# A change to a kernel

A Trainium2 kernel in raw Bass. Each change is traced through the code before it is run; then its result is given, and at the end why.

## The inputs

The reference program's inputs, by name, type and shape:

~~~text
x: float32 [100000, 128]
src: int32 [50000]
dst: int32 [50000]
edge_attr_16: float32 [50000, 16]
edge_weight: float32 [50000]
L0_gnn_lin_w: float32 [3, 128, 128]
L0_gnn_edge_w1: float32 [3, 16, 128]
L0_gnn_edge_b1: float32 [3, 128]
L0_gnn_edge_w2: float32 [3, 128, 128]
L0_gnn_edge_b2: float32 [3, 128]
L0_gnn_bias: float32 [3, 128]
L0_gnn_ln_w: float32 [3, 128]
L0_gnn_ln_b: float32 [3, 128]
L1_gnn_W: float32 [128, 128]
~~~

## The kernel

This version passes the check below. Parts that the changes do not touch are left out, as marked.

~~~python
import concourse.bass as bass
from concourse import mybir
from contextlib import ExitStack
N = 100000
E = 50000
D = 128
DE = 16
LAYERS = 3
P = 128
GT = 4
GROUPS = -(-E // (P * GT))
ITERS = GROUPS // 2
TILES = GROUPS * GT
EP = TILES * P
GE = GT * P
DUMP = N + 1
ROWS_OUT = DUMP + GE
SKIP = 2 * N
LN_EPS = 1e-5
FAR = 2.0 * EP
XP, CHUNKS = 125, GROUPS + 2
CR = N // (XP * CHUNKS)
assert XP * CHUNKS * CR == N
CW = CR * D
TQ = TILES // GT
STAGED_BEFORE = GROUPS * (2 + LAYERS) + 1
class Count:
    def __init__(self, sem, per=1, credit=None):
        self.sem, self.per = sem, per
        self.credit = 2 * per if credit is None else credit
    def done(self, n, k=None):
        return n * self.per + (self.credit + (self.per if k is None else k))
    def free(self, n):
        return n * self.per + (self.credit - self.per)
def gnn(nc, t):
    f32, i32 = mybir.dt.float32, mybir.dt.int32
    ALU, ACT = mybir.AluOpType, mybir.ActivationFunctionType
    ctx = ExitStack()
    with ctx:
        def sb(name, shape, dt=f32):
            return ctx.enter_context(nc.sbuf_tensor(name, shape, dt))
        def ps(name):
            return ctx.enter_context(nc.psum_tensor(name, [P, GE], f32))
        def sem(name):
            return ctx.enter_context(nc.semaphore(name))
# ... lines 46 to 74 left out
        src_a = sb("src_a", [P, TILES], i32)
# ... lines 76 to 89 left out
        before = sb("before", [P, GT * GE])
# ... lines 91 to 104 left out
        stage_idx = sb("stage_idx", [P, 2 * GT], i32)
        stage_idx2 = sb("stage_idx2", [P, 2 * GT], i32)
        stage_idx3 = sb("stage_idx3", [P, 2 * GT], i32)
        stage_row = sb("stage_row", [P, 2 * 2 * GT])
# ... lines 109 to 131 left out
        def sums(q, b, rows=P):
            return psU[q][b % 2][0:rows, (b // 2) * P:(b // 2 + 1) * P]
        def dram(name, shape, dt=f32):
            return nc.dram_tensor(name, shape, dt, kind="Internal").ap()
        node_tab = dram("node_tab", (N, 2))
# ... lines 137 to 165 left out
        own_in = [sem("own_in0"), sem("own_in1")]
        own_kept = Count(sem("own_kept"))
# ... lines 168 to 173 left out
        staged = sem("staged")
# ... lines 175 to 201 left out
        y_ready = Count(sem("y_ready"))
        act_done = Count(sem("act_done"))
        h_ready = Count(sem("h_ready"))
        x1_ready = Count(sem("x1_ready"))
# ... lines 206 to 213 left out
        eqs_ready = Count(sem("eqs_ready"))
        M_done = Count(sem("M_done"))
        m_ready = Count(sem("m_ready"))
        C_done = Count(sem("C_done"))
        c_ready = Count(sem("c_ready"))
        def G(l, i, q):
            return i * 2 + (GROUPS * l + q)
        def cut(buf, q, b, w=P):
            return buf[:, (q * GT + b) * w:(q * GT + b + 1) * w]
        def part(buf, q, w=GE):
            return buf[:, q * w:(q + 1) * w]
        def shift(i, q, d):
            if isinstance(i, int) and not 0 <= i * 2 + q + d < GROUPS:
                return None
            return i + (q + d) // 2, (q + d) % 2
        def bodies(engine, body):
            for i in range(-2, 1):
                body(i, None)
            with engine.Fori(1, ITERS - 2) as i:
                body(i, 1)
            for i in range(ITERS - 2, ITERS + 1):
                body(i, None)
        block = ctx.enter_context(nc.Block())
        @block.sync
        def _(sp):
            def load(dst, src):
                sp.dma_start(dst, src).then_inc(loaded, 16)
            load(dst_b[:, :], t["dst_b"])
            load(dst_b_prev[:, :], t["dst_b_prev"])
            load(dst_b_next[:, :], t["dst_b_next"])
            for k in range(3):
                load(pos_b[:, k * TILES:(k + 1) * TILES], t["pos_b"][k])
            load(ident[:, :], t["ident"])
            load(src_a[:, :], t["src_a"])
            load(dst_a[:, :], t["dst_a"])
            load(dst_a_prev[:, :], t["dst_a_prev"])
            load(dump_a[:, :], t["dump_a"])
            load(ew_a[:, :], t["ew_a"])
            load(before[:, :], t["before"])
            load(lin_w[:, :].rearrange("p (l d) -> p l d", l=LAYERS), t["lin_w"].rearrange("l p d -> p l d"))
            load(edge_w2[:, :].rearrange("p (l d) -> p l d", l=LAYERS), t["edge_w2"].rearrange("l p d -> p l d"))
# ... lines 255 to 257 left out
            load(ln_b[:, :], t["ln_b"].rearrange("(o l) d -> o (l d)", o=1).broadcast_to([P, LAYERS * D]))
            with nc.allow_non_contiguous_dma(reason="six columns"):
                load(ln_cols[:, 0:LAYERS], t["ln_w"].rearrange("l d -> d l"))
                load(ln_cols[:, LAYERS:2 * LAYERS], t["ln_b"].rearrange("l d -> d l"))
# ... lines 262 to 289 left out
            def load_x(c, q):
                sp.dma_start(part(xin, q, CW)[0:XP, :], xv[:, bass.ds(c * CW, CW)]).then_inc(x_in[q], 16)
            def store_based(c, q):
                sp.dma_start(ov[:, bass.ds(c * CW, CW)], part(xout, q, CW)[0:XP, :]).then_inc(base_out[q], 16)
            for q in range(2):
                load_x(q, q)
            with sp.Fori(0, ITERS) as i:
                for q in range(2):
# ... lines 298 to 300 left out
                    store_based(n, q)
                    sp.wait_ge(dup_done.sem, dup_done.free(n))
                    sp.dma_start(part(rows_src, q), t["src_row"][0:1, bass.ds(n * GE, GE)]
                                 .broadcast_to([P, GE])).then_inc(dup_rows[q], 16)
# ... lines 305 to 313 left out
            def load_attr(l, i, q):
                sp.wait_ge(R_done.sem, R_done.free(G(l, i, q)))
                sp.dma_start(part(attr, q), attr_d[:, bass.ds(i * (-2 * GE) + (GROUPS - 1 - q) * GE, GE)]
                             ).then_inc(attr_in[q], 16)
            def load_rows(l, i, q):
                at = i * (-2 * GE) + (GROUPS - 1 - q) * GE
                n = G(l, i, q)
                sp.wait_ge(eq_ready.sem, eq_ready.free(n))
                sp.dma_start(part(rows, q), t["dst_row"][0:1, bass.ds(at, GE)]
                             .broadcast_to([P, GE])).then_inc(rows_in[q], 16)
                sp.wait_ge(U_done.sem, U_done.free(n))
                sp.dma_start(part(rank3, q), rank3_d[:, bass.ds(at, GE)]).then_inc(rank3_in[q], 16)
            def x_dst_rows(i, q):
                return x_dst.rearrange("(c p) d -> p c d", p=P)[
                    :, bass.ds(i * (-2 * GT) + (GROUPS - 1 - q) * GT, GT), :]
            def x_dst_set(q):
                return part(xd, q).rearrange("p (b d) -> p b d", b=GT)
            def keep_x_dst(l, i, q):
                if l == LAYERS - 2:
                    sp.wait_ge(xd_in[q], i * (16 * GT) + 16 * GT)
                    sp.dma_start(x_dst_rows(i, q), x_dst_set(q)).then_inc(xd_stored[q], 16)
            def get_x_dst(l, i, q):
                if l == LAYERS - 1:
                    sp.wait_ge(x1_ready.sem, x1_ready.free(i * 2 + q))
                    sp.dma_start(x_dst_set(q), x_dst_rows(i, q)).then_inc(xd_loaded[q], 16)
            for l in range(LAYERS):
# ... lines 340 to 372 left out
            with sp.Fori(0, ITERS) as i:
                for q in range(2):
                    n = i * 2 + q
                    at = n * GE
                    sp.wait_ge(eqs_ready.sem, eqs_ready.free(n))
                    sp.wait_ge(M_done.sem, M_done.free(n))
                    sp.dma_start(part(rows, q), t["dst_row"][0:1, bass.ds(at, GE)]
                                 .broadcast_to([P, GE])).then_inc(v_loaded[q], 16)
# ... lines 381 to 386 left out
        def _(pool):
            steps = [0]
            def hold(s, value):
                if isinstance(value, int):
                    pool.wait_ge(s, value)
                    return
                r = pool.to_reg(value)
                pool.wait_ge(credits_, 1)
                pool.wait_ge(s, r)
            def peeled(body):
                body(0, True)
                with pool.Fori(1, ITERS) as i:
                    body(i, False)
            pool.memset(zeros[:, :], 0.0).then_inc(zeroed, 1)
            pool.memset(gat[:, :], 0.0)
            pool.memset(xd[:, :], 0.0)
            pool.memset(stage_row[:, :], 0.0)
            pool.memset(own[:, :], 0.0)
            pool.memset(carry[0:1, :], 0.0).then_inc(pool_step, 1)
            node_bound = pool.to_reg(N - 1)
            tab_bound = pool.to_reg(EP)
            out_bound = pool.to_reg(ROWS_OUT - 1)
# ... lines 409 to 412 left out
            def fill_node_tab(i, first):
                for q in range(2):
                    if not first:
                        hold(tab_free[q], i * (16 * GT))
                    pool.tensor_copy(part(stage_idx, q, GT), node_idx_b[:, bass.ds((i * 2 + q) * GT, GT)])
                    pool.tensor_copy(part(stage_row, q, 2 * GT),
                                     node_row_b[:, bass.ds((i * 2 + q) * (2 * GT), 2 * GT)]).then_inc(staged, 1)
                    hold(staged, i * 2 + (q + 1))
                    for b in range(GT):
                        pool.indirect_dma_start(
                            node_tab[:, :], bass.IndirectOffsetOnAxis(ap=cut(stage_idx, q, b, 1), axis=0),
                            cut(stage_row, q, b, 2), None, bounds_check=node_bound,
                            oob_is_err=False).then_inc(tab_free[q], 16)
            peeled(fill_node_tab)
            for q in range(2):
                pool.wait_ge(tab_free[q], 16 * GT * ITERS)
            pool.tensor_copy(part(stage_idx2, 0, GT), src_a[:, (GROUPS - 1) * GT:GROUPS * GT]).then_inc(staged, 1)
            hold(staged, 2 * ITERS + 1)
            steps[0] = 2 * ITERS + 1
            def fetch_own(q):
                for b in range(GT):
                    pool.indirect_dma_start(
                        cut(stage_row, q, b, 2), None, node_tab[:, :],
                        bass.IndirectOffsetOnAxis(ap=cut(stage_idx2, q, b, 1), axis=0),
                        bounds_check=node_bound, oob_is_err=False).then_inc(own_in[q], 16)
            fetch_own(0)
            for l in range(LAYERS):
                last = l == LAYERS - 1
                if l:
                    pool.wait_ge(srcs_ready, 1)
                    for q in range(2):
                        pool.wait_ge(stored[q], 16 + 16 * ITERS * l)
                if last:
                    for q in range(2):
                        pool.wait_ge(base_out[q], 16 * (CHUNKS // 2))
                    pool.wait_ge(edge_stored, 16 * 8)
                idx = src_a if l == 0 else src_row_idx
                table, bound = (t["x"], node_bound) if l == 0 else (h_tab[l - 1], tab_bound)
                def at(i, q):
                    return bass.ds(i * (-2 * GT) + (GROUPS - 1 - q) * GT, GT)
                def fetch(i, q, value):
                    read = T_done if l else g_ready
                    hold(read.sem, read.free(G(l, i, q)))
                    nx = shift(i, q, 1)
                    if l == 0 and nx:
                        hold(own_kept.sem, own_kept.free(nx[0] * 2 + nx[1]))
                        pool.tensor_copy(part(stage_idx2, nx[1], GT), src_a[:, at(*nx)])
                    if l == LAYERS - 2:
                        if shift(i, q, -2):
                            hold(xd_stored[q], i * 16)
                        pool.tensor_copy(part(stage_idx2, q, GT), dst_a[:, at(i, q)])
                    pool.tensor_copy(part(stage_idx, q, GT), idx[:, at(i, q)]).then_inc(staged, 1)
                    hold(staged, value)
                    for b in reversed(range(GT)):
                        pool.indirect_dma_start(
                            cut(gat, q, b), None, table[:, :],
                            bass.IndirectOffsetOnAxis(ap=cut(stage_idx, q, b, 1), axis=0),
                            bounds_check=bound, oob_is_err=False).then_inc(gathered[q], 16)
                    if l == 0 and nx:
                        fetch_own(nx[1])
                    if l == LAYERS - 2:
                        for b in range(GT):
                            pool.indirect_dma_start(
                                cut(xd, q, b), None, t["x"][:, :],
                                bass.IndirectOffsetOnAxis(ap=cut(stage_idx2, q, b, 1), axis=0),
                                bounds_check=node_bound, oob_is_err=False).then_inc(xd_in[q], 16)
                def send_x1(i, q, value):
                    hold(x1_ready.sem, x1_ready.done(i * 2 + q))
                    pool.tensor_copy(part(stage_idx3, q, GT), x1_idx[:, at(i, q)]).then_inc(staged, 1)
                    hold(staged, value)
                    for b in range(GT):
                        pool.indirect_dma_start(
                            out[:, :], bass.IndirectOffsetOnAxis(ap=cut(stage_idx3, q, b, 1), axis=0),
                            cut(x1, q, b), None, bounds_check=node_bound,
                            oob_is_err=False).then_inc(x1_out[q], 16)
                if not last:
                    for q in range(2):
                        fetch(0, q, steps[0] + q + 1)
                    with pool.Fori(1, ITERS - 1) as i:
                        for q in range(2):
                            fetch(i, q, i * 2 + (steps[0] + q + 1))
                    for q in range(2):
                        fetch(ITERS - 1, q, steps[0] + GROUPS - 1 + q)
                    steps[0] += GROUPS
                    continue
                for n in range(5):
                    fetch(n // 2, n % 2, steps[0] + n + 1)
                fetch(2, 1, steps[0] + 6)
                send_x1(0, 0, steps[0] + 7)
                steps[0] += 7
                with pool.Fori(3, ITERS) as i:
                    value = i * 4 + (steps[0] - 12)
                    fetch(i, 0, value + 1)
                    send_x1(i - 3, 1, value + 2)
# ... lines 507 to 516 left out
            for j in range(GT):
                pool.indirect_dma_start(
                    first_v[:, j * D:(j + 1) * D], None, v_tab[:, :],
                    bass.IndirectOffsetOnAxis(ap=first_idx[:, j:j + 1], axis=0),
                    bounds_check=tab_bound, oob_is_err=False).then_inc(firsts_in, 16)
            assert steps[0] == STAGED_BEFORE, steps[0]
            def stage_add(n, q):
                pool.tensor_copy(part(stage_idx, q, GT), add_idx[:, bass.ds(n * GT, GT)]).then_inc(staged, 1)
            def add_message(i, q, next_too=True):
                n = i * 2 + q
# ... lines 527 to 530 left out
                for b in range(GT):
                    pool.indirect_dma_start(
                        out[:, :], bass.IndirectOffsetOnAxis(ap=cut(stage_idx, q, b, 1), axis=0),
                        cut(ho, q, b), None, bounds_check=out_bound,
                        oob_is_err=True, compute_op=ALU.add).then_inc(added, 16)
                if next_too:
                    stage_add(n + 1, 1 - q)
# ... lines 538 to 544 left out
            add_message(ITERS - 1, 1, False)
            pool.wait_ge(added, 16 * GT * GROUPS)
        @block.vector
        def _(dve):
            v = nc.vector
            chain = [0]
            def link(ins):
                chain[0] += 1
                ins.then_inc(dve_step, 1)
                dve.wait_ge(dve_step, chain[0])
            for c in (sum_var, sum_root, row_var, row_root, own_kept, x_based, dup_done, normed, g_ready, T_done, hT_ready, R_done, rT_ready,
                      Z_done, zr_ready, z_ready, eq_ready, U_done, carried, stat_done, U_free, y_ready, act_done, h_ready,
# ... lines 557 to 630 left out
            def add_base(q):
                xi, xo = (part(buf, q, CW)[0:XP, :].rearrange("p (r d) -> p r d", d=D) for buf in (xin, xout))
                bb = base[0:XP, :].rearrange("p (o d) -> p o d", o=1).broadcast_to([XP, CR, D])
                v.tensor_tensor(xo, xi, bb, ALU.add).then_inc(x_based.sem, 1)
# ... lines 635 to 637 left out
            with dve.Fori(0, ITERS) as i:
                for q in range(2):
# ... lines 640 to 650 left out
                    add_base(q)
            dve.wait_ge(dup_done.sem, dup_done.done(GROUPS - 1))
            v.tensor_tensor(tmp_a[:, :], src_f[:, :], dump_a[:, :], ALU.subtract)
            link(v.tensor_scalar(earlier[:, :], earlier[:, :], 0.0, None, ALU.is_equal))
# ... lines 655 to 657 left out
            for l in range(LAYERS):
                first, last = l == 0, l == LAYERS - 1
                LW = slice(l * D, (l + 1) * D)
                K = (14, 8, 16)[l]
                turn = [None, 0, 0]
                def mark(ins):
                    if turn[0] is None:
                        chain[0] += 1
                        value = chain[0]
                    else:
                        turn[2] += 1
                        value = turn[0] * K + (chain[0] - turn[1] * K + turn[2])
                    ins.then_inc(dve_step, 1)
                    return value
                def after(value, alone=False):
                    settle(dve_step, value, alone)
                def step(ins, alone=False):
                    after(mark(ins), alone)
                def settle(s, value, alone=True):
                    if alone and not isinstance(value, int):
                        value = dve.to_reg(value)
                        dve.wait_ge(credits_, 1)
                    dve.wait_ge(s, value)
                def mvs(q):
                    return part(mv, q, 2 * GT).rearrange("p (b k) -> p b k", k=2)
                def scs(q):
                    return part(sc, q, 2 * GT).rearrange("p (b k) -> p b k", k=2)
                def scalars(i, q, c):
                    return cols[:, bass.ds(i * (-8 * GT) + (GROUPS - 1 - q) * (4 * GT), 4 * GT)].rearrange(
                        "p (b k) -> p b k", k=4)[:, :, c]
                def col(buf, q, b, c, w):
                    at = (q * GT + b) * w + c
                    return buf[:, at:at + 1]
                def row_stats(buf, q):
                    for b in range(GT):
                        ins = v.bn_stats(rstats[:, 6 * b:6 * b + 6], cut(buf, q, b))
                    return mark(ins)
                def row_vars(q, value):
                    after(value, alone=True)
                    r = part(rmv, q, 2 * GT).rearrange("p (b k) -> p b k", k=2)
                    for b in range(GT):
                        ins = v.bn_aggr(r[:, b, :], rstats[:, 6 * b:6 * b + 6])
                    ins.then_inc(row_var.sem, 1)
                def row_scales(q, at, done, extra):
                    r = part(rmv, q, 2 * GT).rearrange("p (b k) -> p b k", k=2)
                    s2 = part(rsc, q, 2 * GT).rearrange("p (b k) -> p b k", k=2)
                    dve.wait_ge(row_root.sem, row_root.done(at))
                    step(v.reciprocal(s2[:, :, 0], s2[:, :, 0]))
                    if extra is not None:
                        dve.wait_ge(own_in[q], extra)
                        own_dis = part(stage_row, q, 2 * GT).rearrange("p (b k) -> p b k", k=2)[:, :, 1]
                        step(v.tensor_tensor(s2[:, :, 0], s2[:, :, 0], own_dis, ALU.mult))
                    v.scalar_tensor_tensor(s2[:, :, 1], r[:, :, 0], -1.0, s2[:, :, 0],
                                           ALU.mult, ALU.mult).then_inc(done.sem, 1)
                def norm_stats(i, q):
                    dve.wait_ge(g_ready.sem, g_ready.free(G(l, i, q)))
                    dve.wait_ge(gathered[q], i * (16 * GT) + 16 * GT)
                    return row_stats(gat, q)
                def columns(i, q):
                    return mark(v.tensor_copy(part(stage_cols, q, 4 * GT),
                                              cols[:, bass.ds(i * (-8 * GT) + (GROUPS - 1 - q) * (4 * GT), 4 * GT)]))
                def equal(i, q, bs):
                    n = G(l, i, q)
                    if bs[0] == GT - 1:
                        dve.wait_ge(rows_in[q], i * 16 + (16 * (ITERS * l + 1)))
                        dve.wait_ge(U_done.sem, U_done.free(n))
                    for b in bs:
                        ins = v.tensor_scalar(cut(eq, q, b), cut(rows, q, b), col(stage_cols, q, b, 0, 4),
                                              None, ALU.is_equal)
                    if bs[-1] == 0:
                        ins.then_inc(eq_ready.sem, 1)
                def join(i, q):
                    n = G(l, i, q)
                    dve.wait_ge(zr_ready.sem, zr_ready.done(G(l - 1, i, q)))
                    for b in reversed(range(GT)):
                        zb = z[:, b * P:(b + 1) * P]
                        ins = v.scalar_tensor_tensor(cut(z2, q, b), psH[:, b * P:(b + 1) * P],
                                                     col(stage_cols, q, b, 3, 4), zb, ALU.mult, ALU.add)
                    ins.then_inc(z_ready.sem, 1)
                def take(i, q, s):
                    b = GT - 1 - s
                    dve.wait_ge(U_done.sem, U_done.done(G(l, i, q), s + 1))
                    v.tensor_copy(carry[0:1, LW], sums(q, b, 1)).then_inc(carried.sem, 1)
                    v.bn_stats(stats[:, 6 * b:6 * b + 6], sums(q, b)).then_inc(stat_done.sem, 1)
                def sum_vars(i, q):
                    n = G(l, i, q)
                    settle(stat_done.sem, stat_done.done(n))
                    for b in range(GT):
                        ins = v.bn_aggr(mvs(q)[:, b, :], stats[:, 6 * b:6 * b + 6])
                    step(ins)
                    dve.wait_ge(act_done.sem, act_done.free(n))
                    v.tensor_tensor(scs(q)[:, :, 0], mvs(q)[:, :, 1], scalars(i, q, 2), ALU.mult
                                    ).then_inc(sum_var.sem, 1)
                def scale1(i, q):
                    dve.wait_ge(sum_root.sem, sum_root.done(G(l, i, q)))
                    return mark(v.reciprocal(scs(q)[:, :, 0], scs(q)[:, :, 0]))
                def scale2(i, q):
                    return mark(v.tensor_tensor(scs(q)[:, :, 0], scs(q)[:, :, 0], scalars(i, q, 1), ALU.mult))
                def scale3(i, q):
                    v.scalar_tensor_tensor(scs(q)[:, :, 1], mvs(q)[:, :, 0], -1.0, scs(q)[:, :, 0],
                                           ALU.mult, ALU.mult).then_inc(y_ready.sem, 1)
                def centred(i, q):
                    for b in range(GT):
                        ins = v.scalar_tensor_tensor(cut(y, q, b), sums(q, b), col(mv, q, b, 0, 2),
                                                     ln_w[:, LW], ALU.subtract, ALU.mult)
                    ins.then_inc(U_free.sem, 1)
                def affine(i, q):
                    dve.wait_ge(U_free.sem, U_free.done(i * 2 + q))
                    for b in range(GT):
                        ins = v.scalar_tensor_tensor(cut(y, q, b), cut(y, q, b), col(sc, q, b, 0, 2),
                                                     ln_b[:, LW], ALU.mult, ALU.add)
                    return mark(ins)
                def make_x1(i, q):
                    dve.wait_ge(xd_loaded[q], i * 16 + 16)
                    if shift(i, q, -2):
                        dve.wait_ge(x1_out[q], i * (16 * GT))
                    dve.wait_ge(zz_ready.sem, zz_ready.free(i * 2 + q))
                    return mark(v.scalar_tensor_tensor(part(x1, q), part(y, q), 0.0, part(xd, q), ALU.max, ALU.add))
                def one(i, q):
                    this, before, nx, rows3 = (shift(i, q, d) for d in (0, -1, 1, 3))
                    rows3 = rows3 if first else None
                    if nx:
                        value = columns(*nx)
                    if before:
                        value = scale1(*before)
                    if this:
                        take(*this, 0)
                    if before or nx:
                        after(value)
                    if before:
                        value = scale2(*before)
                    if nx:
                        equal(*nx, (3, 2))
                    if before:
                        after(value)
                        if last:
                            centred(*before)
                        else:
                            scale3(*before)
                    if this:
                        take(*this, 1)
                    if nx:
                        equal(*nx, (1, 0))
                    if last and before:
                        y_value = affine(*before)
                    if this:
                        take(*this, 2)
                    if rows3:
                        r_value = norm_stats(*rows3)
                    if nx and not first:
                        join(*nx)
                    if last and before:
                        after(y_value)
                        x_value = make_x1(*before)
                    if this:
                        take(*this, 3)
                    if last and before:
                        after(x_value, alone=True)
                        r_value = row_stats(x1, before[1])
                    if this:
                        sum_vars(*this)
                    if rows3:
                        row_vars(rows3[1], r_value)
                        row_scales(rows3[1], G(l, *rows3), normed, rows3[0] * (16 * GT) + 16 * GT)
                    if last and before:
                        row_vars(before[1], r_value)
                        row_scales(before[1], before[0] * 2 + (GROUPS + before[1]), x1_ready, None)
                def body(i, lo):
                    turn[:] = [i, lo, 0] if lo is not None else [None, 0, 0]
                    for q in range(2):
                        one(i, q)
                    if lo is not None:
                        assert turn[2] == K, (l, turn[2])
                        chain[0] += K * (ITERS - 3)
                bodies(dve, body)
                if first:
                    dve.wait_ge(own_kept.sem, own_kept.done(GROUPS - 1))
                    ow = own[:, :].rearrange("p (c k) -> p c k", k=2)
                    link(v.tensor_copy(src_row_idx[:, :], ow[:, :, 0]))
                    link(v.tensor_copy(cc[:, :, 3], ow[:, :, 1]))
                    v.engine_nop().then_inc(srcs_ready, 1)
            start = chain[0]
            with dve.Fori(0, ITERS) as i:
                for q in range(2):
                    n = i * 2 + q
                    dve.wait_ge(m_ready.sem, m_ready.free(n))
                    v.tensor_copy(part(stage_cols, q, 4 * GT),
                                  cols_out[:, bass.ds(n * (4 * GT), 4 * GT)]).then_inc(dve_step, 1)
                    dve.wait_ge(dve_step, n + (start + 1))
                    dve.wait_ge(v_loaded[q], i * 48 + 48)
                    dve.wait_ge(C_done.sem, C_done.free(n))
                    for b in range(GT):
                        c0 = (q * GT + b) * 4
                        v.tensor_scalar(cut(eq, q, b), cut(rows, q, b), stage_cols[:, c0:c0 + 1],
                                        stage_cols[:, c0 + 1:c0 + 2], ALU.is_equal, ALU.mult)
                        ins = v.tensor_scalar(cut(same_src, q, b, GE), part(rows_src, q),
                                              stage_cols[:, c0 + 2:c0 + 3], None, ALU.is_equal)
                    ins.then_inc(eqs_ready.sem, 1)
        @block.scalar
        def _(act):
# ... lines 858 to 864 left out
            def roots(done, to, var, q):
                s = part(to, q, 2 * GT).rearrange("p (b k) -> p b k", k=2)[:, :, 0]
                a.activation(s, var, ACT.Sqrt, bias=eps[:, :]).then_inc(done.sem, 1)
            def second(buf, q, c):
                return part(buf, q, 2 * GT).rearrange("p (b k) -> p b k", k=2)[:, :, c]
            for l in range(LAYERS):
                first, last = l == 0, l == LAYERS - 1
                table = v_tab if last else h_tab[l]
                def norm_root(i, q):
                    act.wait_ge(row_var.sem, row_var.done(G(l, i, q)))
                    roots(row_root, rsc, second(rmv, q, 1), q)
                def norm(i, q):
                    act.wait_ge(normed.sem, normed.done(G(l, i, q)))
                    act.wait_ge(T_done.sem, T_done.free(G(l, i, q)))
                    for b in range(GT):
                        c = (q * GT + b) * 2
                        ins = a.activation(cut(x_normed, q, b), cut(gat, q, b), ACT.Relu,
                                           bias=rsc[:, c + 1:c + 2], scale=rsc[:, c:c + 1])
                    ins.then_inc(g_ready.sem, 1)
                    act.wait_ge(own_in[q], i * (16 * GT) + 16 * GT)
                    a.copy(own[:, bass.ds(i * (-4 * GT) + (GROUPS - 1 - q) * (2 * GT), 2 * GT)],
                           part(stage_row, q, 2 * GT)).then_inc(own_kept.sem, 1)
                def turned(i, q):
                    act.wait_ge(T_done.sem, T_done.done(G(l, i, q)))
                    if first:
                        a.copy(part(hT, q), psT[:, :]).then_inc(hT_ready.sem, 1)
                    else:
                        a.activation(part(hT, q), psT[:, :], ACT.Relu, bias=ln_cols[:, LAYERS + l - 1:LAYERS + l],
                                     scale=ln_cols[:, l - 1:l]).then_inc(hT_ready.sem, 1)
                def mlp(i, q):
                    act.wait_ge(R_done.sem, R_done.done(G(l, i, q)))
                    a.activation(part(rT, q), psR[:, :], ACT.Relu).then_inc(rT_ready.sem, 1)
                def keep_z(i, q):
                    n = G(l, i, q)
                    act.wait_ge(Z_done.sem, Z_done.done(n))
                    if first:
                        act.wait_ge(U_done.sem, U_done.free(n))
                        a.copy(part(z2, q), psZ[:, :]).then_inc(z_ready.sem, 1)
                    else:
                        act.wait_ge(z_ready.sem, z_ready.done(n) - 1)
                        a.copy(z[:, :], psZ[:, :]).then_inc(zr_ready.sem, 1)
                def store(i, q):
                    act.wait_ge(act_done.sem, act_done.done(G(l, i, q)))
                    act.dma_start(
                        table[1:EP + 1, :].rearrange("(c p) d -> p c d", p=P)[
                            :, bass.ds(i * (-2 * GT) + (GROUPS - 1 - q) * GT, GT), :],
                        part(ho, q).rearrange("p (b d) -> p b d", b=GT)).then_inc(stored[q], 16)
                def sum_roots(i, q):
                    act.wait_ge(sum_var.sem, sum_var.done(G(l, i, q)))
                    roots(sum_root, sc, second(sc, q, 0), q)
                def keep_normed(i, q):
                    act.wait_ge(y_ready.sem, y_ready.done(G(l, i, q)))
                    act.wait_ge(stored[q], i * 16 + (16 + 16 * ITERS * l))
                    for b in range(GT):
                        c = (q * GT + b) * 2
                        ins = a.activation(cut(ho, q, b), sums(q, b), ACT.Identity,
                                           bias=sc[:, c + 1:c + 2], scale=sc[:, c:c + 1])
                    ins.then_inc(act_done.sem, 1)
                    store(i, q)
                def x1_root(i, q):
                    act.wait_ge(row_var.sem, row_var.done(i * 2 + (GROUPS + q)))
                    roots(row_root, rsc, second(rmv, q, 1), q)
                def x1_norm(i, q):
                    act.wait_ge(x1_ready.sem, x1_ready.done(i * 2 + q))
                    act.wait_ge(T2_done.sem, T2_done.free(i * 2 + q))
                    for b in range(GT):
                        c = (q * GT + b) * 2
                        ins = a.activation(cut(zz, q, b), cut(x1, q, b), ACT.Relu,
                                           bias=rsc[:, c + 1:c + 2], scale=rsc[:, c:c + 1])
                    ins.then_inc(zz_ready.sem, 1)
                def turned_x1(i, q):
                    act.wait_ge(T2_done.sem, T2_done.done(i * 2 + q))
                    a.copy(zT[:, :], psT[:, :]).then_inc(zT_ready.sem, 1)
                def keep_v(i, q):
                    act.wait_ge(V_done.sem, V_done.done(i * 2 + q))
                    act.wait_ge(stored[q], i * 16 + (16 + 16 * ITERS * l))
                    a.copy(part(ho, q), psR[:, :]).then_inc(act_done.sem, 1)
                    store(i, q)
                def one(i, q):
                    this, before, before2, nx, nx2, rows3 = (shift(i, q, d) for d in (0, -1, -2, 1, 2, 3))
                    rows3 = rows3 if first else None
                    if before and not last:
                        keep_normed(*before)
                    if before2 and last:
                        turned_x1(*before2)
                    if nx:
                        keep_z(*nx)
                    if before2 and last:
                        keep_v(*before2)
                    if nx2:
                        turned(*nx2)
                        mlp(*nx2)
                    if this:
                        sum_roots(*this)
                    if rows3:
                        norm_root(*rows3)
                        norm(*rows3)
                    if last and before:
                        x1_root(*before)
                        x1_norm(*before)
                def body(i, lo):
                    for q in range(2):
                        one(i, q)
                bodies(act, body)
            for q in range(2):
                act.wait_ge(stored[q], 16 + 16 * ITERS * LAYERS)
            with act.Fori(0, ITERS) as i:
                for q in range(2):
                    n = i * 2 + q
                    act.wait_ge(M_done.sem, M_done.done(n))
                    for b in range(GT):
                        c = (q * GT + b) * 4 + 3
                        ins = a.activation(z[:, b * P:(b + 1) * P], psZ[:, b * P:(b + 1) * P], ACT.Copy,
                                           scale=stage_cols[:, c:c + 1])
                    ins.then_inc(m_ready.sem, 1)
                    act.wait_ge(C_done.sem, C_done.done(n))
                    act.wait_ge(staged, n + (STAGED_BEFORE + 1))
                    a.copy(part(ho, q), psT[:, :]).then_inc(c_ready.sem, 1)
        @block.tensor
        def _(pe):
            T = nc.tensor
# ... lines 986 to 999 left out
            for l in range(LAYERS):
                first, last = l == 0, l == LAYERS - 1
                LW = slice(l * D, (l + 1) * D)
                def turn(i, q):
                    n = G(l, i, q)
                    if first:
                        pe.wait_ge(g_ready.sem, g_ready.done(n))
                    else:
                        pe.wait_ge(gathered[q], i * (16 * GT) + (16 * GT * (ITERS * l + 1)))
                    pe.wait_ge(hT_ready.sem, hT_ready.done(n) - 1)
                    for b in range(GT):
                        ins = T.transpose(psT[:, b * P:(b + 1) * P], cut(x_normed if first else gat, q, b), ident[:, :])
                    ins.then_inc(T_done.sem, 1)
                def mlp(i, q):
                    n = G(l, i, q)
                    pe.wait_ge(rT_ready.sem, rT_ready.done(n) - 1)
                    held = i * 16 + (16 * (ITERS * l + 1))
                    held = held if isinstance(held, int) else pe.to_reg(held)
                    pe.wait_ge(credits_, 1)
                    pe.wait_ge(attr_in[q], held)
                    T.matmul(psR[:, :], edge_w1[:, LW], part(attr, q), start=True, stop=True).then_inc(R_done.sem, 1)
                def per_edge(i, q, bs):
                    n = G(l, i, q)
                    if bs[0] == GT - 1:
                        pe.wait_ge(hT_ready.sem, hT_ready.done(n))
                        pe.wait_ge(rT_ready.sem, rT_ready.done(n))
                        pe.wait_ge(z_ready.sem, z_ready.done(n) - 1)
                        if not first:
                            pe.wait_ge(zr_ready.sem, zr_ready.done(G(l - 1, i, q)) - 1)
                    for b in bs:
                        zb = psZ[:, b * P:(b + 1) * P]
                        hb = zb if first else psH[:, b * P:(b + 1) * P]
                        T.matmul(hb, cut(hT, q, b), lin_w[:, LW], start=True, stop=not first)
                        ins = T.matmul(zb, cut(rT, q, b), edge_w2[:, LW], start=not first, stop=True)
                    if bs[-1] == 0:
                        ins.then_inc(Z_done.sem, 1)
                def tile_sum(i, q, s):
                    n, b = G(l, i, q), GT - 1 - s
                    if s == 0:
                        pe.wait_ge(z_ready.sem, z_ready.done(n))
                        pe.wait_ge(eq_ready.sem, eq_ready.done(n))
                        pe.wait_ge(rank3_in[q], i * 16 + (16 * (ITERS * l + 1)))
                        if last:
                            pe.wait_ge(U_free.sem, U_free.free(i * 2 + q))
                        else:
                            pe.wait_ge(act_done.sem, act_done.free(n))
                    if s >= 2:
                        pe.wait_ge(stat_done.sem, stat_done.done(n, s - 1))
                    T.matmul(sums(q, b), cut(eq, q, b), cut(z2, q, b), start=True, stop=False)
                def tile_carry(i, q, s):
                    n, b = G(l, i, q), GT - 1 - s
                    value = carried.done(n, s)
                    value = value if isinstance(value, int) else pe.to_reg(value)
                    pe.wait_ge(credits_, 1)
                    pe.wait_ge(carried.sem, value)
                    T.matmul(sums(q, b), rank3[:, (q * GT + b) * P:(q * GT + b + 1) * P], carry[:, LW],
                             start=False, stop=True).then_inc(U_done.sem, 1)
                def turn_x1(i, q):
                    pe.wait_ge(zz_ready.sem, zz_ready.done(i * 2 + q))
                    for b in range(GT):
                        ins = T.transpose(psT[:, b * P:(b + 1) * P], cut(zz, q, b), ident[:, :])
                    ins.then_inc(T2_done.sem, 1)
                def make_v(i, q):
                    pe.wait_ge(zT_ready.sem, zT_ready.done(i * 2 + q))
                    pe.wait_ge(act_done.sem, act_done.done(G(l, i, q)) - 1)
                    for b in range(GT):
                        ins = T.matmul(psR[:, b * P:(b + 1) * P], zT[:, b * P:(b + 1) * P], out_w[:, :],
                                       start=True, stop=True)
                    ins.then_inc(V_done.sem, 1)
                def one(i, q):
                    this, before2, nx, nx2 = (shift(i, q, d) for d in (0, -2, 1, 2))
                    before2 = before2 if last else None
                    if this:
                        tile_sum(*this, 0)
                        tile_carry(*this, 0)
                        tile_sum(*this, 1)
                    if before2:
                        if nx:
                            pe.wait_ge(hT_ready.sem, hT_ready.done(G(l, *nx)))
                        turn_x1(*before2)
                    if nx:
                        per_edge(*nx, (3, 2))
                    if this:
                        tile_carry(*this, 1)
                        tile_sum(*this, 2)
                    if nx:
                        per_edge(*nx, (1, 0))
                    if before2:
                        make_v(*before2)
                    if this:
                        tile_carry(*this, 2)
                        tile_sum(*this, 3)
                    if nx2:
                        turn(*nx2)
                        if before2:
                            pe.wait_ge(act_done.sem, act_done.done(G(l, *before2)))
                        mlp(*nx2)
                    if this:
                        tile_carry(*this, 3)
                def body(i, lo):
                    for q in range(2):
                        one(i, q)
                bodies(pe, body)
            with pe.Fori(0, ITERS) as i:
                for q in range(2):
                    n = i * 2 + q
                    pe.wait_ge(v_loaded[q], i * 48 + 48)
                    pe.wait_ge(eqs_ready.sem, eqs_ready.done(n))
                    pe.wait_ge(m_ready.sem, m_ready.done(n) - 1)
                    for b in range(GT):
                        ins = T.matmul(psZ[:, b * P:(b + 1) * P], cut(eq, q, b), cut(v_in, q, b), start=True, stop=True)
                    ins.then_inc(M_done.sem, 1)
                    pe.wait_ge(m_ready.sem, m_ready.done(n))
                    pe.wait_ge(c_ready.sem, c_ready.done(n) - 1)
                    for b in range(GT):
                        for k in range(GT):
                            s0 = (q * GT + k) * GE + b * P
                            ins = T.matmul(psT[:, b * P:(b + 1) * P], same_src[:, s0:s0 + P],
                                           z[:, k * P:(k + 1) * P], start=(k == 0), stop=(k == GT - 1))
                    ins.then_inc(C_done.sem, 1)
def kernel(x, src, dst, edge_attr_16, edge_weight, L0_gnn_lin_w, L0_gnn_edge_w1, L0_gnn_edge_b1, L0_gnn_edge_w2,
           L0_gnn_edge_b2, L0_gnn_bias, L0_gnn_ln_w, L0_gnn_ln_b, L1_gnn_W):
    import numpy as np
    import concourse.bacc as bacc
    from concourse import mybir as mb
    from concourse.bass_utils import run_bass_kernel_spmd
    def padded(a, fill):
        return np.concatenate([a, np.full((EP - E,) + a.shape[1:], fill, a.dtype)])
    def lay_a(a):
        return np.ascontiguousarray(a.reshape(TILES, P).T)
    def lay_b(a):
        return np.ascontiguousarray(a.reshape(P, TILES))
# ... lines 1132 to 1134 left out
    prev, after = np.concatenate([none, dst_p[:-1]]), np.concatenate([dst_p[1:], none])
# ... lines 1136 to 1138 left out
    before = (c[None, None, :] < (c.reshape(GT, P).T)[:, :, None]).astype(np.float32).reshape(P, GT * GE)
    arrays = {
# ... lines 1141 to 1143 left out
        "dump_a": lay_a(np.tile(np.arange(GE, dtype=np.float32) + DUMP, GROUPS)),
# ... lines 1145 to 1156 left out
    t = {k: nc.dram_tensor(f"in_{k}", a.shape, mb.dt.from_np(a.dtype), kind="ExternalInput").ap()
         for k, a in arrays.items()}
    t["out"] = nc.dram_tensor("out", (ROWS_OUT, D), mb.dt.float32, kind="ExternalOutput").ap()
# ... lines 1160 to 1163 left out
~~~

## The check

Each version is built for the chip and then run in the instruction-level simulator with its race detector on. The run must end, and the outputs must be finite and agree with the reference within bounds. A version can fail by a data race, a semaphore race, a deadlock, NaN or inf, wrong values, a read of memory that it has not written, or a refusal by the build. The simulator fills memory that was never written with NaN and refuses most reads of bytes that still belong to an earlier tile. The race detector takes semaphore waits and drains, with what follows from them, as order. Queue order serves between TensorE's matmuls and transposes, except in the row-tile case below; on another engine it does not order a compute instruction's write after an earlier compute instruction's read, whatever the distance. It also counts as data races, when nothing orders them, two engines on one PSUM bank and 32-partition quadrant, reads included; two matmuls from different row tiles of one tiling mode into one bank and quadrant; and two Pool instructions in which different Q7 cores both read or both write the same 16 partitions, the cores being counted from each operand's start partition. A wait on an engine's compute instruction covers its earlier compute instructions. Most reads of SBUF or PSUM bytes last written under another tensor's name are refused, padding included.

## Change 1, to the kernel above

~~~diff
--- before.py
+++ after.py
@@ -23,7 +23,7 @@
 assert XP * CHUNKS * CR == N
 CW = CR * D
 TQ = TILES // GT
-STAGED_BEFORE = GROUPS * (2 + LAYERS) + 1
+STAGED_BEFORE = GROUPS * (2 + LAYERS)
 class Count:
     def __init__(self, sem, per=1, credit=None):
         self.sem, self.per = sem, per
@@ -226,12 +226,13 @@
             if isinstance(i, int) and not 0 <= i * 2 + q + d < GROUPS:
                 return None
             return i + (q + d) // 2, (q + d) % 2
-        def bodies(engine, body):
-            for i in range(-2, 1):
+        def bodies(engine, body, last):
+            lo = 2 if last else 1
+            for i in range(-2, lo):
                 body(i, None)
-            with engine.Fori(1, ITERS - 2) as i:
-                body(i, 1)
-            for i in range(ITERS - 2, ITERS + 1):
+            with engine.Fori(lo, ITERS - 2) as i:
+                body(i, lo)
+            for i in range(ITERS - 2, ITERS + lo):
                 body(i, None)
         block = ctx.enter_context(nc.Block())
         @block.sync
@@ -426,16 +427,7 @@
             peeled(fill_node_tab)
             for q in range(2):
                 pool.wait_ge(tab_free[q], 16 * GT * ITERS)
-            pool.tensor_copy(part(stage_idx2, 0, GT), src_a[:, (GROUPS - 1) * GT:GROUPS * GT]).then_inc(staged, 1)
-            hold(staged, 2 * ITERS + 1)
-            steps[0] = 2 * ITERS + 1
-            def fetch_own(q):
-                for b in range(GT):
-                    pool.indirect_dma_start(
-                        cut(stage_row, q, b, 2), None, node_tab[:, :],
-                        bass.IndirectOffsetOnAxis(ap=cut(stage_idx2, q, b, 1), axis=0),
-                        bounds_check=node_bound, oob_is_err=False).then_inc(own_in[q], 16)
-            fetch_own(0)
+            steps[0] = 2 * ITERS
             for l in range(LAYERS):
                 last = l == LAYERS - 1
                 if l:
@@ -453,10 +445,8 @@
                 def fetch(i, q, value):
                     read = T_done if l else g_ready
                     hold(read.sem, read.free(G(l, i, q)))
-                    nx = shift(i, q, 1)
-                    if l == 0 and nx:
-                        hold(own_kept.sem, own_kept.free(nx[0] * 2 + nx[1]))
-                        pool.tensor_copy(part(stage_idx2, nx[1], GT), src_a[:, at(*nx)])
+                    if l == 0:
+                        hold(own_kept.sem, own_kept.free(i * 2 + q))
                     if l == LAYERS - 2:
                         if shift(i, q, -2):
                             hold(xd_stored[q], i * 16)
@@ -468,8 +458,12 @@
                             cut(gat, q, b), None, table[:, :],
                             bass.IndirectOffsetOnAxis(ap=cut(stage_idx, q, b, 1), axis=0),
                             bounds_check=bound, oob_is_err=False).then_inc(gathered[q], 16)
-                    if l == 0 and nx:
-                        fetch_own(nx[1])
+                    if l == 0:
+                        for b in range(GT):
+                            pool.indirect_dma_start(
+                                cut(stage_row, q, b, 2), None, node_tab[:, :],
+                                bass.IndirectOffsetOnAxis(ap=cut(stage_idx, q, b, 1), axis=0),
+                                bounds_check=node_bound, oob_is_err=False).then_inc(own_in[q], 16)
                     if l == LAYERS - 2:
                         for b in range(GT):
                             pool.indirect_dma_start(
@@ -828,8 +822,8 @@
                         one(i, q)
                     if lo is not None:
                         assert turn[2] == K, (l, turn[2])
-                        chain[0] += K * (ITERS - 3)
-                bodies(dve, body)
+                        chain[0] += K * (ITERS - 2 - lo)
+                bodies(dve, body, last)
                 if first:
                     dve.wait_ge(own_kept.sem, own_kept.done(GROUPS - 1))
                     ow = own[:, :].rearrange("p (c k) -> p c k", k=2)
@@ -941,16 +935,16 @@
                     a.copy(part(ho, q), psR[:, :]).then_inc(act_done.sem, 1)
                     store(i, q)
                 def one(i, q):
-                    this, before, before2, nx, nx2, rows3 = (shift(i, q, d) for d in (0, -1, -2, 1, 2, 3))
+                    this, before, before3, nx, nx2, rows3 = (shift(i, q, d) for d in (0, -1, -3, 1, 2, 3))
                     rows3 = rows3 if first else None
                     if before and not last:
                         keep_normed(*before)
-                    if before2 and last:
-                        turned_x1(*before2)
+                    if before3 and last:
+                        turned_x1(*before3)
                     if nx:
                         keep_z(*nx)
-                    if before2 and last:
-                        keep_v(*before2)
+                    if before3 and last:
+                        keep_v(*before3)
                     if nx2:
                         turned(*nx2)
                         mlp(*nx2)
@@ -965,7 +959,7 @@
                 def body(i, lo):
                     for q in range(2):
                         one(i, q)
-                bodies(act, body)
+                bodies(act, body, last)
             for q in range(2):
                 act.wait_ge(stored[q], 16 + 16 * ITERS * LAYERS)
             with act.Fori(0, ITERS) as i:
@@ -1067,16 +1061,16 @@
                                        start=True, stop=True)
                     ins.then_inc(V_done.sem, 1)
                 def one(i, q):
-                    this, before2, nx, nx2 = (shift(i, q, d) for d in (0, -2, 1, 2))
-                    before2 = before2 if last else None
+                    this, before3, nx, nx2 = (shift(i, q, d) for d in (0, -3, 1, 2))
+                    before3 = before3 if last else None
                     if this:
                         tile_sum(*this, 0)
                         tile_carry(*this, 0)
                         tile_sum(*this, 1)
-                    if before2:
+                    if before3:
                         if nx:
                             pe.wait_ge(hT_ready.sem, hT_ready.done(G(l, *nx)))
-                        turn_x1(*before2)
+                        turn_x1(*before3)
                     if nx:
                         per_edge(*nx, (3, 2))
                     if this:
@@ -1084,22 +1078,22 @@
                         tile_sum(*this, 2)
                     if nx:
                         per_edge(*nx, (1, 0))
-                    if before2:
-                        make_v(*before2)
+                    if before3:
+                        make_v(*before3)
                     if this:
                         tile_carry(*this, 2)
                         tile_sum(*this, 3)
                     if nx2:
                         turn(*nx2)
-                        if before2:
-                            pe.wait_ge(act_done.sem, act_done.done(G(l, *before2)))
+                        if before3:
+                            pe.wait_ge(act_done.sem, act_done.done(G(l, *before3)))
                         mlp(*nx2)
                     if this:
                         tile_carry(*this, 3)
                 def body(i, lo):
                     for q in range(2):
                         one(i, q)
-                bodies(pe, body)
+                bodies(pe, body, last)
             with pe.Fori(0, ITERS) as i:
                 for q in range(2):
                     n = i * 2 + q
~~~

### Trace

1. The hunks, in order.
 - `STAGED_BEFORE` loses its `+ 1`. It is used by the builder's assert and by the final ACT wait on `staged`.
 - `bodies` gains `last`. With `lo = 2` the peeled trips, the loop and the tail move by one; otherwise `lo = 1`.
 - Pool prologue: the copy to `stage_idx2`, its `staged` increment, its hold, `fetch_own` and `fetch_own(0)` go.
 - `fetch`: the hold on `own_kept` is now for the same group.
 - `fetch`: the own-row gathers into `stage_row` now use `stage_idx` and raise `own_in[q]`.
 - DVE: `chain[0] += K * (ITERS - 2 - lo)`, and `bodies(dve, body, last)`.
 - ACT `one`: `turned_x1` and `keep_v` move from offset -2 to -3 (psT, psR, zT, `ho`, `act_done`).
 - PE `one`: `turn_x1`, `make_v` and the `act_done` wait before `mlp` move to -3 (psT, psR).

2. Does the `staged` arithmetic hold? GROUPS = ceil(50000/512) = 98 and ITERS = 49. The fill gives 98, so `steps[0] = 2 * ITERS` is 98. Layers 0 and 1 add 98 each, giving 294. The last layer has 98 fetches and 98 sends, giving 490. `GROUPS * (2 + LAYERS)` is 490. In layer 0 the holds are 99, 100, then 101 and 102 at i=1, and 195, 196 at the end, each equal to the copies made. The counts agree.

3. Can the own gathers in layer 0 overwrite a live `stage_row` or `stage_idx`? `free(n)` is n+1 and `done(n)` is n+3 with two credits. Group 2 therefore holds for 3, the `own_kept` of group 0. That copy on ACT follows `act.wait_ge(own_in[q], ...)`, so the own gathers of group 0 have landed and have finished with their indices. It also follows the `normed` wait, and `normed` comes after the DVE read of `own_dis`. The main gathers on `stage_idx` are covered by the hold on `g_ready.free`. Both holds stand before the new `tensor_copy`, so the slot is free.

4. Who orders the first trip and the change of layer? For groups 0 and 1, `pool.wait_ge(tab_free[q], 16 * GT * ITERS)` covers the fill's DMAs, which read `stage_idx` and `stage_row` and write `node_tab`. The first source slice is `at(0, 0)`, starting at 97*4, the same slice the removed copy took. Layer 1 starts after `srcs_ready`, which DVE raises after `own_kept.done(97)`, so every own gather has landed. `stage_idx2` is now first written in layer 1 by the `dst_a` copy, before its DMAs read it, with `staged` between. Each `own_in[q]` still gains 64 per group. This part closes.

5. Do the loop bounds fit? For the last layer the peeled trips are -2 to 1, the loop runs 2 to 46, and the tail runs 47 to 50. At i=2, q=0, `shift(i, q, -3)` is `(i - 2, 1)`, group 1, which is valid. At i=50, q=0 it is 100-3 = 97, the final group; at q=1 it is None. The loop has 45 trips and 49-2-2 = 45. For the other layers lo=1 gives 46, the former count. DVE emits nothing at i=50. The bounds close.

6. Does psT survive the move on PE? Let p be the position `i * 2 + q`. At p, `turn_x1(p-3)` follows a wait on `hT_ready` for p+1, so ACT has read the earlier transpose. `make_v(p-3)` waits on `zT_ready` before `turn(p+2)` writes psT. The order is kept.

7. Do two slots of `zz` suffice? At ACT position p, `x1_norm(p-1)` waits `T2_done.free(p-1)`, which is the transpose of p-3. ACT already waited for that transpose in `turned_x1(p-3)` at the start of the same position. There is no cycle here.

8. Who else waits on what `keep_v` signals? `keep_v` increments `act_done`, now at ACT position p for group p-3. DVE has, with no exception for the last layer, `dve.wait_ge(act_done.sem, act_done.free(n))` in `sum_vars`, which runs as `sum_vars(*this)`. Since `free(n)` = n+1 = `done(n-2)`, position p needs group p-2. Is that group's increment still reachable from ACT before ACT needs this DVE result?

9. Run the last layer by hand; G for position p is 196+p. After layers 0 and 1, `act_done` holds 2 + 196 = 198.
 - Position 0: `sum_vars` needs 197. It passes.
 - Position 1: it needs 198. It passes.
 - Position 2: it needs 199, the first `keep_v`, that of group 0.
 - ACT at position 2: `before3` is shift(1, 0, -3), index -1, so None. There is no `keep_v`. ACT does `keep_z(3)`, `turned(4)`, `mlp(4)`, then `sum_roots(2)`, which waits `sum_var.done(198)`.
 - The increment of `sum_var` for group 2 is on the `tensor_tensor` after DVE's wait for 199.
 - `keep_v(0)` stands at ACT position 3, behind `sum_roots(2)` in ACT's stream.

 Thus DVE waits on ACT's position 3, while ACT at position 2 waits on DVE.

10. Can another increment release it? In the last layer `keep_normed` is skipped by `if before and not last`, so `keep_v` alone raises `act_done`. Its input is also held back: PE issues `make_v(0)` only at position 3. Before the change `before2` at position 2 was group 0, so `keep_v(0)` preceded `sum_roots(2)` and gave 199 in time. The credit count agrees with that schedule. The cycle does not depend on timing. The Trainium skill's hang page names unsatisfiable semaphore waits as a usual cause of a kernel-level hang.

11. PE's moved wait `act_done.done(G(l, *before3))` before `mlp` matches `keep_v(p-3)` at the same ACT position and adds no cycle of its own. `keep_v` also keeps its wait on `stored[q]` before writing `ho`.

12. Weighing: the pool rewrite, the counts and the bounds close. One fault is certain on every schedule: in the last layer, at position 2, DVE's `sum_vars` waits for `act_done` 199 while ACT's `sum_roots` waits for that `sum_var`. No printed line shows a race or wrong value met earlier. The forecast is a hang.

Verdict before the run: it deadlocks (chance of passing: 3 in 100).

### Result

The version deadlocked.

~~~text
DeadlockException: Deadlock detected!
simulate(): machine quiescent with 43 timeline(s) still parked — deadlock:
  core 0 I-2553: parked on SemWait { wait: SyncWait { sync_type: semaphore, id: 173, ant_name: Some("act_done"), wait_mode: sem_ge_imm, wait_value: Some(199), wait_reg: None }, receive_overhead_ns: 7 }
  core 0 I-3824: parked on SemWait { wait: SyncWait { sync_type: semaphore, id: 154, ant_name: Some("sum_var"), wait_mode: sem_ge_imm, wait_value: Some(201), wait_reg: None }, receive_overhead_ns: 8 }
[cut]
~~~

## Trying a fix

Step 9 found it: 199 is `act_done.free(198)` in `sum_vars` of position 2, and 201 is `sum_var.done(198)` in ACT's `sum_roots(2)`; the cut hides the other waits. `keep_v` moved one position, so the last layer's wait must ask for one group less.

~~~diff
--- before.py
+++ after.py
@@ -740,5 +740,5 @@
                         ins = v.bn_aggr(mvs(q)[:, b, :], stats[:, 6 * b:6 * b + 6])
                     step(ins)
-                    dve.wait_ge(act_done.sem, act_done.free(n))
+                    dve.wait_ge(act_done.sem, act_done.free(n - 1 if last else n))
                     v.tensor_tensor(scs(q)[:, :, 0], mvs(q)[:, :, 1], scalars(i, q, 2), ALU.mult
                                     ).then_inc(sum_var.sem, 1)
~~~

Position p now needs `keep_v(p-3)`, which ACT runs before `sum_roots(p)`, so the cycle opens. The risk is `sc`: within the last layer `affine(p-2)` is its last reader, and DVE waits for it at p-1. For positions 0 and 1, Pool's waits on `stored`, then the gathers and `U_done`, put layer 1's `keep_normed` first. The left-out lines could hide another fault, but a pass is likely. Chance of passing: 88 in 100.

The patched version passed the check.

The pass confirms that one group less opens the circle and that no second fault hid behind it in this check; the patched version was not run on a chip. It cures the fault and gives up no part of the change. The wait still holds DVE for `keep_v(p-3)`, more order than `sc` needs in the last layer. For positions 0 and 1 the pass does not show which wait carries the order.

## Why change 1 failed

The rule comes from the code: each stream runs past a wait only when its count is reached, so an increment that a wait still needs must not stand behind an instruction that needs the waiter's result. A chip would hang too (not run); the Trainium skill's page on debugging hangs names unsatisfiable waits as a cause.

The trace in hindsight. Steps 8 to 10 decided it, and their counts hold.

Step 3 has one false word: "the new `tensor_copy`". The copy into `stage_idx` before `hold(staged, value)` is unchanged; only the hold on `own_kept` for the same group is new. Its conclusion stands.

The other counts recompute: 490 for `staged`, 45 and 46 loop trips, group 97 at i=50. The patched version keeps the changed Pool prologue, `fetch` and bounds, so its pass in the simulator settles those doubts for the check. Step 9's starting count includes the two credits of `act_done`; the lines that give them are left out, and the parked DVE wait agrees with that count.

To carry over. When a pipeline stage that raises a semaphore is moved later in its stream, recompute every wait on that semaphore and check that no increment which a wait still needs stands behind an instruction which needs that waiter's result. A wait shared by all layers may guard a reader that the changed layer does not have.
